# A change to a kernel

A Trainium2 kernel in Tile for eight cores. Each change is traced through the code before it is run; then its result is given, and at the end why.

## The inputs

From the reference program:

~~~python
kernel_name = 'mk_xattn_seq_d2_seqx_r8_20038a'
~~~

The reference program's inputs, by name, type and shape, before any split over the cores:

~~~text
x: bfloat16 [64, 64, 256]
ctx_2048: bfloat16 [64, 64, 256]
L0_xattn_Wg: bfloat16 [32, 64]
L0_xattn_bg: bfloat16 [32]
L0_xattn_Wtheta: bfloat16 [32, 64]
L0_xattn_btheta: bfloat16 [32]
L0_xattn_Wphi: bfloat16 [32, 64]
L0_xattn_bphi: bfloat16 [32]
L0_xattn_Wz: bfloat16 [64, 32]
L0_xattn_bz: bfloat16 [64]
L0_xattn_gamma: bfloat16 [64]
L0_xattn_beta: bfloat16 [64]
L1_xattn_ln1_w: bfloat16 [256]
L1_xattn_ln1_b: bfloat16 [256]
L1_xattn_ln2_w: bfloat16 [256]
L1_xattn_ln2_b: bfloat16 [256]
L1_xattn_maa_x: bfloat16 [256]
L1_xattn_maa_w1: bfloat16 [256, 160]
L1_xattn_maa_w2: bfloat16 [5, 32, 256]
L1_xattn_maa_stack: bfloat16 [5, 256]
L1_xattn_time_decay: bfloat16 [256]
L1_xattn_decay_w1: bfloat16 [256, 64]
L1_xattn_decay_w2: bfloat16 [64, 256]
L1_xattn_faaaa: bfloat16 [32, 8]
L1_xattn_Wr: bfloat16 [256, 256]
L1_xattn_Wk: bfloat16 [256, 256]
L1_xattn_Wv: bfloat16 [256, 256]
L1_xattn_Wg: bfloat16 [256, 256]
L1_xattn_Wo: bfloat16 [256, 256]
L1_xattn_gn_w: bfloat16 [256]
L1_xattn_gn_b: bfloat16 [256]
L1_xattn_ffn_maa_k: bfloat16 [256]
L1_xattn_ffn_maa_r: bfloat16 [256]
L1_xattn_ffn_Wk: bfloat16 [256, 256]
L1_xattn_ffn_Wr: bfloat16 [256, 256]
L1_xattn_ffn_Wv: bfloat16 [256, 256]
~~~

## The kernel

This version passes the check below.

~~~python
import ml_dtypes
import numpy as np
import concourse.bass as bass
from concourse import mybir
from concourse.kernels.custom_comms.operand import get_peer_info
from concourse.libnrt import PhysicalAddress, logical_to_physical_core_id
ALU = mybir.AluOpType
AF = mybir.ActivationFunctionType
AX = mybir.AxisListType
BF = mybir.dt.bfloat16
F32 = mybir.dt.float32
B, C, CI, E = 8, 64, 32, 256
EPS = 1e-5
GROUPS = [list(range(8))]
def input_shard_spec():
    ranks = ("core_a", "core_b", "hbm")
    return {"x": (ranks, None, None), "ctx_2048": (ranks, None, None)}
def _constants():
    p = np.arange(128)
    ident = np.eye(128)
    blk = (p[:, None] // 8 == p[None, :] // 8).astype(np.float64)
    cols = {}
    parts = []
    at = 0
    def put(name, a):
        nonlocal at
        cols[name] = (at, at + a.shape[1])
        parts.append(a)
        at += a.shape[1]
    put("ident", ident)
    put("ones", np.ones((128, 128)))
    put("mean", np.full((128, 128), 1 / 256))
    put("ctr", ident - 1 / 256)
    put("nmean", np.full((128, 128), -1 / 256))
    put("blk", blk)
    put("blkm", blk / 8)
    put("c8", ident - blk / 8)
    for d in range(8):
        put(f"ce{d}", blk * ((p[None, :] % 8 == d) - 1 / 8))
    return np.concatenate(parts, 1).astype(ml_dtypes.bfloat16), cols
def kernel(tc, ins, outs):
    nc = tc.nc
    V, S, G, T = nc.vector, nc.scalar, nc.gpsimd, nc.tensor
    mm = T.matmul
    table, cols = _constants()
    ctab = nc.inline_tensor(table, name="ctab")
    L0 = lambda n: ins["L0_xattn_" + n]
    L1 = lambda n: ins["L1_xattn_" + n]
    with tc.sbuf_pool(name="w", bufs=1) as wp:
        qbc = lambda ap: ap.rearrange("p q (b c) -> p q b c", b=B)
        def ps(shape, dtype=F32):
            return pp.tile(shape, dtype, name="mm")
        def sb(name, shape, dtype=BF):
            return wp.tile(shape, dtype, name=name)
        w0 = tc.sbuf_pool(name="w0", bufs=1)
        t0 = tc.sbuf_pool(name="t0", bufs=2)
        w0p, tp = w0.__enter__(), t0.__enter__()
        def sb0(name, shape, dtype=BF):
            return w0p.tile(shape, dtype, name=name)
        xa = sb0("xa", [128, 4, E])
        ca = sb0("ca", [128, 4, E])
        wph = sb0("wph", [32, 2, 64])
        wth = sb0("wth", [32, 2, 64])
        wg0 = sb0("wg0", [32, 2, 64])
        bph = sb0("bph", [32, 1])
        wz = sb0("wz", [64, 32])
        con = sb("con", [128, table.shape[1]])
        K = lambda n: con[:, cols[n][0] : cols[n][1]]
        dup = lambda ap: ap.unsqueeze(1).to_broadcast([32, 2, 64])
        nc.sync.dma_start(out=wph[:], in_=dup(L0("Wphi")[:, :]))
        nc.scalar.dma_start(out=wth[:], in_=dup(L0("Wtheta")[:, :]))
        nc.sync.dma_start(out=ca[:], in_=ins["ctx_2048"].rearrange("b c e -> (b c) e").rearrange("(g p) e -> p g e", p=128))
        nc.scalar.dma_start(out=con[:, 0:256], in_=ctab[:, 0:256])
        nc.sync.dma_start(out=xa[:], in_=ins["x"].rearrange("b c e -> (b c) e").rearrange("(g p) e -> p g e", p=128))
        nc.scalar.dma_start(out=bph[:], in_=L0("bphi").rearrange("(a b) -> a b", b=1))
        nc.sync.dma_start(out=wz[:], in_=L0("Wz")[:, :])
        nc.scalar.dma_start(out=wg0[:], in_=dup(L0("Wg")[:, :]))
        wraw = {}
        for i, n in enumerate(("Wv", "Wk", "Wr", "Wg", "Wo", "ffn_Wk", "ffn_Wr", "ffn_Wv")):
            wraw[n] = sb("r_" + n, [128, 2, E])
            nc.sync.dma_start(out=wraw[n][:], in_=L1(n).rearrange("(k p) e -> p k e", p=128))
        amat = sb0("amat", [128, 2, 64])
        gmat = sb0("gmat", [128, 2, 64])
        gz = sb0("gz", [128, 4, 2, 2, 66])
        V.memset(amat[:], 0.0)
        V.memset(gmat[:], 0.0)
        G.memset(gz[:, :, :, :, 64:65], 1.0)
        S.preload_act_table_set("exp_and_others")
        vr = sb("vr", [32, E])
        names = ["ln1_w", "ln1_b", "ln2_w", "ln2_b", "maa_x", "time_decay", "gn_w", "gn_b", "ffn_maa_k", "ffn_maa_r"]
        row = {n: i for i, n in enumerate(names)}
        for n, i in row.items():
            G.dma_start(out=vr[i : i + 1, :], in_=L1(n).rearrange("(a e) -> a e", a=1))
        row["u"] = 10
        G.dma_start(out=vr[10:11, :], in_=L1("faaaa").rearrange("h s -> (h s)").rearrange("(a e) -> a e", a=1))
        row["stack"] = 11
        G.dma_start(out=vr[11:16, :], in_=L1("maa_stack")[:, :])
        for j in range(2):
            G.dma_start(out=vr[16 + 8 * j : 24 + 8 * j, :], in_=ins["ctx_2048"][:, j, :])
        gb = sb("gb", [128, 2, 64])
        G.dma_start(out=gb[:, 0], in_=L0("gamma").rearrange("(a e) -> a e", a=1).to_broadcast([128, 64]))
        G.dma_start(out=gb[:, 1], in_=L0("beta").rearrange("(a e) -> a e", a=1).to_broadcast([128, 64]))
        s0 = sb("s0", [128, 2, B, 8])
        for h in range(2):
            G.dma_start(
                out=s0[:, h],
                in_=ins["ctx_2048"]
                .rearrange("b c e -> b (c e)")[:, 512 + 1024 * h : 1536 + 1024 * h]
                .rearrange("b (p d) -> p b d", d=8),
            )
        w1 = sb("w1", [128, 2, 384])
        V.memset(w1[:].bitcast(F32), 0.0)
        w2 = sb("w2", [128, 3, E])
        V.memset(w2[:].bitcast(F32), 0.0)
        oneb = sb("oneb", [128, 1], F32)
        V.memset(oneb[:], 0.0)
        for half in range(2):
            V.memset(oneb[64 * half + 32 : 64 * half + 33], 30.0)
        for h in range(2):
            nc.sync.dma_start(
                out=w1[:, h, 0:320].rearrange("p (i k) -> p i k", k=64)[:, :, 0:32],
                in_=L1("maa_w1")[128 * h : 128 * h + 128, :].rearrange("p (i k) -> p i k", k=32),
            )
        for half in range(2):
            n = 3 - half
            nc.sync.dma_start(
                out=w2[64 * half : 64 * half + 32, 0:n, :],
                in_=L1("maa_w2")[half::2].rearrange("i k e -> k i e"),
            )
            nc.sync.dma_start(
                out=w2[64 * half + 32 : 64 * half + 33, 0:n, :], in_=L1("maa_stack")[half::2].unsqueeze(0),
            )
        dw1 = sb("dw1", [128, 2, 64])
        nc.sync.dma_start(out=dw1[:], in_=L1("decay_w1").rearrange("(h p) o -> p h o", h=2))
        dw2 = sb("dw2", [65, E])
        nc.sync.dma_start(out=dw2[64:65, :], in_=L1("time_decay").rearrange("(a e) -> a e", a=1))
        nc.sync.dma_start(out=dw2[0:64, :], in_=L1("decay_w2")[:, :])
        nc.sync.dma_start(out=con[:, 256:], in_=ctab[:, 256:])
        pp0 = tc.psum_pool(name="ps0", bufs=3)
        pq0 = pp0.__enter__()
        p0 = lambda tag, shape, bufs, dtype=F32: pq0.tile(shape, dtype, name=tag, bufs=bufs)
        idle = sb0("idle", [128, 512])
        V.memset(idle[:], 0.0)
        pwarm = p0("t", [128, 512], 2)
        for i in range(10):
            mm(pwarm[:], lhsT=idle[:, 0:128], rhs=idle[:], start=True, stop=True)
        pa = p0("f", [128, 66], 4)
        mm(pa[:, 0:64], lhsT=wph[:].rearrange("k a b -> k (a b)"), rhs=wth[:, 0], start=True, stop=True)
        mm(pa[:, 64:65], lhsT=wth[:].rearrange("k a b -> k (a b)"), rhs=bph[:], start=True, stop=True)
        for j in range(2):
            V.tensor_copy(amat[64 * j : 64 * j + 64, j], pa[64 * j : 64 * j + 64, 0:64])
        qb = sb("qb", [128, 1], F32)
        V.tensor_copy(qb[:], pa[:, 64:65])
        pz = p0("f", [32, 64], 4, BF)
        T.transpose(pz[:], wz[:], K("ident")[0:64, 0:64])
        wzt = sb0("wzt", [32, 64])
        V.tensor_copy(wzt[:], pz[:])
        pm = p0("f", [128, 64], 4)
        mm(pm[:], lhsT=wg0[:].rearrange("k a b -> k (a b)"), rhs=wzt[:].rearrange("k (c q) -> k q c", q=4), start=True, stop=True)
        for j in range(2):
            V.tensor_copy(gmat[64 * j : 64 * j + 64, j], pm[64 * j : 64 * j + 64, :])
        qts = [sb0(f"qt{i}", [128, 2, E]) for i in range(2)]
        for i in range(2):
            pq = p0("f", [128, 2, E], 4)
            mm(pq[:], lhsT=amat[:].rearrange("k a b -> k (a b)"), rhs=ca[:, 2 * i : 2 * i + 2, :], start=True, stop=True)
            S.activation(qts[i][:], pq[:], AF.Identity, bias=qb[:])
        def mix(n, w, i):
            width = w.shape[2]
            cur, prv = sb(f"mc_{n}", [128, 2, width]), sb(f"mp_{n}", [128, 2, width])
            for h in range(2):
                G.tensor_scalar(cur[:, h, 0:width], w[:, h], der[:, i, h : h + 1], None, ALU.mult)
                G.tensor_scalar(prv[:, h, 0:width], w[:, h], col(n, h), None, ALU.mult)
            mixed[n] = (cur, prv)
        wys = sb("wys", [128, 2, 2, 4, 2, 4, 16])
        pstat = p0("stat", [1, 256], 1)
        pairs = B // 2
        pfs, ets = {}, {}
        def scores(g):
            pf = [p0("f", [128, 2, E], 4) for _ in range(2)]
            for h in range(2):
                for bb in range(2):
                    hp = slice(64 * bb, 64 * bb + 64)
                    mm(pf[bb][:, h], lhsT=qts[g // 2][hp, g % 2, h * 128 : h * 128 + 128], rhs=xa[hp, g, :], start=True, stop=True)
                    pfs[g, bb] = pf[bb]
        def top(g, bb):
            nm = tp.tile([128, 2], F32, name="nm", bufs=4)
            V.tensor_reduce(nm[:], pfs[g, bb][:], AX.X, ALU.max, negate=True)
            return nm
        def expo(g, bb, nm):
            et = tp.tile([128, 2, E], BF, name="et", bufs=4)
            for h in range(2):
                S.activation(et[:, h], pfs[g, bb][:, h], AF.Exp, bias=nm[:, h : h + 1])
            ets[g, bb] = et
        def values(g):
            pg = p0("t", [128, 2, 2, 128], 2)
            for gg in range(2):
                for jh in range(2):
                    mm(pg[:, gg, jh], lhsT=xa[:, g + gg, jh * 128 : jh * 128 + 128],
                       rhs=gmat[:].rearrange("k a b -> k (a b)"), start=True, stop=True)
            S.copy(gz[:, g : g + 2].rearrange("p g j b l -> p (g j) b l")[:, :, :, 0:64],
                   pg[:].rearrange("p g j (b l) -> p (g j) b l", b=2))
        def turned(g, bb):
            pt = p0("t", [128, 2, E], 2, BF)
            for jh in range(2):
                for ih in range(2):
                    T.transpose(pt[:, jh, ih * 128 : ih * 128 + 128], ets[g, bb][:, ih, jh * 128 : jh * 128 + 128], K("ident"))
            return pt
        def stats(g):
            pair = wys[:, g // 2].rearrange("p s q h b c -> p s q h (b c)")[:, :, :, :, 32 * (g % 2) : 32 * (g % 2) + 32]
            for h in range(2):
                mm(pstat[:], lhsT=K("ones")[:, 0:1], rhs=pair[:, :, :, h].rearrange("p s q n -> p (s q) n"),
                   start=g + h == 0, stop=g + h == 4)
        scores(0)
        nms = [top(0, bb) for bb in range(2)]
        values(0)
        for bb in range(2):
            expo(0, bb, nms[bb])
        scores(1)
        mixed = {}
        for g in range(pairs):
            nxt = g + 1 < pairs
            if g == 1:
                values(2)
            etts = []
            for bb in range(2):
                pt = turned(g, bb)
                if nxt:
                    nm = top(g + 1, bb)
                ett = tp.tile([128, 2, E], BF, name="ett", bufs=3)
                V.tensor_copy(ett[:], pt[:])
                etts.append(ett)
                if nxt:
                    expo(g + 1, bb, nm)
            pw = p0("w", [128, 2, 2, 65], 1)
            for bb in range(2):
                for ih in range(2):
                    for jh in range(2):
                        mm(pw[:, bb, ih, :], lhsT=etts[bb][:, jh, ih * 128 : ih * 128 + 128], rhs=gz[:, g, jh, bb, 0:65],
                           start=jh == 0, stop=jh == 1)
            if g + 2 < pairs:
                scores(g + 2)
            rc = tp.tile([128, 2, 2, 1], F32, name="rc")
            V.reciprocal(rc[:], pw[:, :, :, 64:65])
            for bb in range(2):
                V.tensor_tensor(
                    wys[:, g // 2, 0, :, :, 2 * (g % 2) + bb, :],
                    pw[:, bb, :, 0:64].rearrange("p h (q c) -> p q h c", q=4),
                    rc[:, bb].unsqueeze(1).to_broadcast([128, 4, 2, 16]), ALU.mult,
                )
            pair = wys[:, g // 2].rearrange("p s q h b c -> p s q h (b c)")[:, :, :, :, 32 * (g % 2) : 32 * (g % 2) + 32]
            S.activation(pair[:, 1], pair[:, 0], AF.Square)
            if g:
                stats(g - 1)
            if g == 1:
                vec = sb("vec", [128, 2, 32], F32)
                vst = sb("vst", [128, 2, 2, B])
                for h in range(2):
                    pv = p0("t", [128, 32], 2, BF)
                    T.transpose(pv[:], vr[:, h * 128 : h * 128 + 128], K("ident")[0:32, 0:32])
                    S.copy(vec[:, h], pv[:])
                    S.copy(vst[:, h].rearrange("p j b -> p (j b)"), pv[:, 16:32])
                col = lambda n, h, i=0: vec[:, h, row[n] + i : row[n] + i + 1]
                der = sb("der", [128, 5, 2], F32)
                for i, n in enumerate(("maa_x", "ffn_maa_k", "ffn_maa_r")):
                    G.tensor_scalar(der[:, i], vec[:, :, row[n]], -1.0, 1.0, ALU.mult, ALU.add)
                for i, n in enumerate(("gn_w", "gn_b")):
                    G.tensor_scalar(der[:, 3 + i], vec[:, :, row[n]], 0.5, None, ALU.mult)
                mix("maa_x", w1, 0)
                lnb = sb("lnb", [128, 2, 2])
                for i, n in enumerate(("ln2_b", "ln1_b")):
                    G.tensor_copy(lnb[:, i], vec[:, :, row[n]])
                    for h in range(2):
                        G.tensor_scalar(vst[:, h, i], vst[:, h, i], col(n, h), None, ALU.subtract)
                lnb2 = lnb[:, 0]
                b1x = sb("b1x", [128, 4, 2, 64])
                G.tensor_copy(b1x[:], lnb[:, 1].unsqueeze(1).unsqueeze(3).to_broadcast([128, 4, 2, 64]))
                blku = sb("blku", [128, 2, 128])
                for h in range(2):
                    G.tensor_scalar(blku[:, h], K("blk"), col("u", h), None, ALU.mult)
        stats(pairs - 1)
        epst = sb("epst", [128, 1], F32)
        G.memset(epst[:], EPS)
        onef = sb("onef", [8, 128], F32)
        G.memset(onef[:], 1.0 / (64 * 256))
        stat = sb("stat", [1, 8, 16], F32)
        V.tensor_reduce(stat[:], pstat[:].rearrange("p (m b c) -> p m c b", b=2, c=16), AX.X, ALU.add)
        every = sb("every", [8, 128], F32)
        spare = sb("spare", [1, 4], F32)
        S.activation(spare[:, 0:1], stat[:, 0, 0:1], AF.Abs_reciprocal_sqrt, bias=epst[0:1])
        with tc.collective(replica_groups=GROUPS, shared_outs=[every[:]], sems=1) as cc:
            (recv,) = cc.sems
            inc = cc.remote_dma_broadcast_einops(every[:], stat[:].rearrange("p m c -> p (m c)"), remote_sem=recv, repeat="R p f -> S (R p) f")
            cc.wait_inc(recv, inc, acquire=[every[:]])
        pp0.__exit__(None, None, None)
        psl = tc.psum_pool(name="ps", bufs=6)
        pp = psl.__enter__()
        wt = {}
        def turn(n, eng, scale=None):
            wt[n] = sb("t_" + n, [128, 2, E])
            pw = ps([128, 2, E], BF)
            for h in range(2):
                for k in range(2):
                    T.transpose(pw[:, h, k * 128 : k * 128 + 128], wraw[n][:, k, h * 128 : h * 128 + 128], K("ident"))
            if scale is not None:
                S.activation(wt[n][:], pw[:], AF.Copy, scale=scale)
            else:
                (V.tensor_copy if eng is V else S.copy)(wt[n][:], pw[:])
        xt = sb("xt", [128, 2, 4, 2, 64])
        for g in range(2):
            px = ps([128, 2, 256], BF)
            for h in range(2):
                for i in range(2):
                    T.transpose(px[:, h, i * 128 : i * 128 + 128], xa[:, 2 * g + i, h * 128 : h * 128 + 128], K("ident"))
            S.copy(xt[:, g], px[:].rearrange("p h (n q) -> p q h n", q=4))
        pcs = [pp.tile([128, 2, 256], F32, name="patt", bufs=2) for _ in range(2)]
        def centre(g, src, first):
            for h in range(2):
                mm(pcs[g][:, h], lhsT=K("ctr"), rhs=src[:, :, h], start=first and h == 0, stop=False)
                mm(pcs[g][:, h], lhsT=K("nmean"), rhs=src[:, :, 1 - h], start=False, stop=not first and h == 1)
        perm = lambda ap: ap.rearrange("p (c q) -> p q c", q=4)
        gexp = sb("gexp", [128, 4, 8, 16])
        G.tensor_copy(gexp[:], perm(gb[:, 0]).unsqueeze(2).to_broadcast([128, 4, 8, 16]))
        wyg = sb("wyg", [128, 2, 512])
        for n in ("Wv", "Wk"):
            turn(n, V)
        for g in range(2):
            V.tensor_tensor(wyg[:, g], wys[:, g, 0].rearrange("p q h b c -> p (q h b c)"),
                            gexp[:].rearrange("p q a c -> p (q a c)"), ALU.mult)
        for n in ("Wr", "Wg"):
            turn(n, V)
        pst = ps([128, 2, 64])
        mm(pst[:].rearrange("p s l -> p (s l)"), lhsT=onef[:], rhs=every[:], start=True, stop=True)
        pb = ps([128, 3])
        for o in range(3):
            for h in range(2):
                mm(pb[:, o : o + 1], lhsT=w1[:, h, 128 * o : 128 * o + 128], rhs=lnb[:, 1, h : h + 1], start=h == 0, stop=h == 1)
        for g in range(2):
            centre(g, xt[:, g], True)
        thb = sb("thb", [128, 3], F32)
        V.tensor_tensor(thb[:], pb[:], oneb[:].to_broadcast([128, 3]), ALU.add)
        mean, msq, var = (sb(f"bn{i}", [128, 64], F32) for i in range(3))
        v4 = lambda ap: ap.rearrange("p (q c) -> p q c", q=4)
        S.activation(msq[:], pst[:, 0], AF.Square)
        V.tensor_tensor(var[:], pst[:, 1], msq[:], ALU.subtract)
        rse = sb("rse", [128, 4, 8, 16])
        S.activation(rse[:], v4(var[:]).unsqueeze(2).to_broadcast([128, 4, 8, 16]), AF.Abs_reciprocal_sqrt, bias=epst[:])
        sh = sb("sh", [128, 3, 4, 16])
        S.copy(sh[:, 0], v4(pst[:, 0]))
        G.tensor_tensor(sh[:, 1], sh[:, 0], perm(gb[:, 0]), ALU.mult)
        G.tensor_tensor(sh[:, 2], sh[:, 1], rse[:, :, 0], ALU.mult)
        G.tensor_tensor(sh[:, 1], perm(gb[:, 1]), sh[:, 2], ALU.subtract)
        t0.__exit__(None, None, None)
        w0.__exit__(None, None, None)
        tpl = tc.sbuf_pool(name="t", bufs=1)
        tp = tpl.__enter__()
        vdram = nc.dram_tensor("vdram", [2, 128, 512], BF)
        fl = lambda ap: ap.rearrange("p q h n -> p (q h n)")
        tds, w4s = [], []
        for g in range(2):
            w4 = sb(f"w4{g}", [128, 4, 8, 16], F32)
            G.memset(w4[:, :, :, 0:1], 0.0)
            w4s.append(w4)
            td = sb(f"td{g}", [65, 4, 64])
            G.memset(td[64:65], 1.0)
            tds.append(td)
        fins = [sb(f"fin{g}", [128, 2, E]) for g in range(2)]
        def late_weights():
            turn("ffn_Wk", S)
            turn("ffn_Wr", S)
            for i, n in ((1, "k"), (2, "r")):
                cur, prv = sb(f"mc_{n}", [128, 2, E]), sb(f"mp_{n}", [128, 2, E])
                w, name = wt["ffn_W" + n], "ffn_maa_" + n
                for h in range(2):
                    S.activation(cur[:, h], w[:, h], AF.Copy, scale=der[:, i, h : h + 1])
                    S.activation(prv[:, h], w[:, h], AF.Copy, scale=col(name, h))
                mixed[name] = (cur, prv)
            turn("Wo", S)
            turn("ffn_Wv", S, 0.5)
            pw = ps([128, 2, E])
            for h in range(2):
                for o in range(2):
                    for k in range(2):
                        mm(pw[:, h, o * 128 : o * 128 + 128], lhsT=wraw["Wo"][:, k, h * 128 : h * 128 + 128],
                           rhs=K("ctr" if k == o else "nmean"), start=k == 0, stop=k == 1)
            S.copy(woc[:], pw[:])
            pb = ps([128, 2])
            for h in range(2):
                for k in range(2):
                    mm(pb[:, h : h + 1], lhsT=wt["ffn_Wk"][:, k, h * 128 : h * 128 + 128], rhs=lnb2[:, k : k + 1], start=k == 0, stop=k == 1)
            S.copy(kb[:], pb[:])
        kb = sb("kb", [128, 2], F32)
        woc = sb("woc", [128, 2, E])
        LOOP = ("ad", "sd", "rsd")
        def one(g):
            def t(name, shape, dtype=BF):
                return tp.tile(shape, dtype, name=f"{name}_{g}", bufs=2 if name in LOOP else 1)
            def rstd(parts, w, n):
                pvar = ps([128, n])
                for i, sq in enumerate(parts):
                    mm(pvar[:], lhsT=w, rhs=sq, start=i == 0, stop=i == len(parts) - 1)
                rs = t("rs", [128, n])
                S.activation(rs[:], pvar[:], AF.Abs_reciprocal_sqrt, bias=epst[:])
                return rs
            zs = t("zs", [128, 4, 2, 64])
            V.tensor_tensor(fl(zs[:]), wyg[:, g], rse[:].rearrange("p q a c -> p (q a c)"), ALU.mult)
            pc = pcs[g]
            centre(g, zs, False)
            yield
            sq = t("sq", [128, 2, 256])
            S.activation(sq[:], pc[:], AF.Square)
            us = t("un", [128, 2, 256])
            for h in range(2):
                V.tensor_scalar(us[:, h], pc[:, h], col("ln1_w", h), None, ALU.mult)
            rs = rstd([sq[:, 0], sq[:, 1]], K("mean"), 256)
            zc = t("zc", [128, 2, 256])
            S.copy(zc[:], pc[:])
            xp = t("xp", [128, 5, 2, 64])
            V.tensor_tensor(
                xp[:, 1:5].rearrange("p q h n -> p h q n"), us[:].rearrange("p h (q n) -> p h q n", q=4),
                rs[:].rearrange("p (q n) -> p q n", q=4).unsqueeze(1).to_broadcast([128, 2, 4, 64]), ALU.mult,
            )
            blocks = xp[:].rearrange("p q h (b c) -> p q (h b) c", b=4)
            V.tensor_copy(
                xp[:, 0].rearrange("p h (b c) -> p h b c", b=4)[:, :, :, 0:1],
                vst[:, :, 1, 4 * g : 4 * g + 4].unsqueeze(3),
            )
            V.tensor_copy(blocks[:, 0, :, 1:16], blocks[:, 4, :, 0:15])
            cur, prv = xp[:, 1:5], xp[:, 0:4]
            sx = t("sx", [128, 4, 2, 64])
            V.tensor_tensor(fl(sx[:]), fl(prv), fl(cur), ALU.subtract)
            xn = t("xn", [128, 4, 2, 64])
            G.tensor_tensor(fl(xn[:]), fl(cur), fl(b1x[:]), ALU.add)
            z = t("z", [128, 2, 4, 64])
            G.tensor_tensor(
                zs[:].rearrange("p q h (b c) -> p q (h b) c", b=4), zs[:].rearrange("p q h (b c) -> p q (h b) c", b=4),
                sh[:, 1].unsqueeze(2).to_broadcast([128, 4, 8, 16]), ALU.add,
            )
            G.tensor_tensor(z[:].rearrange("p h q n -> p q h n"), zs[:], xt[:, g], ALU.add)
            zf = lambda h: z[:, h].rearrange("p q n -> p (q n)")
            if g == 1:
                S.activation(spare[:, 2:3], rs[0:1, 0:1], AF.Exp)
            yield
            wc, wpv = mixed["maa_x"]
            th = t("th", [128, 3, 256])
            for a, b in ((1, 3), (0, 1)):
                pth = ps([128, b - a, 256])
                for o in range(a, b):
                    oo = slice(128 * o, 128 * o + 128)
                    for h in range(2):
                        mm(pth[:, o - a], lhsT=wc[:, h, oo], rhs=cur[:, :, h], start=h == 0, stop=False)
                    for h in range(2):
                        mm(pth[:, o - a], lhsT=wpv[:, h, oo], rhs=prv[:, :, h], start=False, stop=h == 1)
                for o in range(a, b):
                    S.activation(th[:, o], pth[:, o - a], AF.Tanh, bias=thb[:, o : o + 1])
            def mixed_inputs(which):
                pys = []
                for i, *_ in which:
                    py = ps([128, 4, 2, 64])
                    strip = slice(64 * (i % 2), 64 * (i % 2) + 64)
                    for h in range(2):
                        mm(py[:, :, h], lhsT=w2[strip, i // 2, h * 128 : h * 128 + 128], rhs=th[strip, i // 2], start=True, stop=True)
                    pys.append(py)
                out = []
                for (i, via, eng), py in zip(which, pys):
                    y = t(f"y{i}", [128, 4, 2, 64])
                    if via is S:
                        S.copy(y[:], py[:])
                        V.tensor_tensor(fl(y[:]), fl(y[:]), fl(sx[:]), ALU.mult)
                    else:
                        V.tensor_tensor(fl(y[:]), fl(py[:]), fl(sx[:]), ALU.mult)
                    if eng is None:
                        out.append(y)
                        continue
                    x5 = t(f"x5{i}", [128, 4, 2, 64])
                    eng.tensor_tensor(fl(x5[:]), fl(y[:]), fl(xn[:]), ALU.add)
                    out.append(x5)
                return out
            def project(x5, n):
                po = ps([128, 4, 2, 64])
                for h in range(2):
                    for k in range(2):
                        mm(po[:, :, h], lhsT=wt[n][:, k, h * 128 : h * 128 + 128], rhs=x5[:, :, k], start=k == 0, stop=k == 1)
                return po
            yield
            x5v, yw = mixed_inputs(((2, V, V), (1, S, None)))
            yield
            vt = t("vt", [128, 4, 2, 64])
            S.copy(vt[:], project(x5v, "Wv")[:])
            nc.scalar.dma_start(out=vdram[g], in_=fl(vt[:]))
            vrep = t("vrep", [128, 8, 512])
            src = vdram[g].rearrange("(h d) t -> h d t", d=8)
            for i in range(2):
                nc.sync.dma_start(
                    out=vrep[:, 4 * i : 4 * i + 4],
                    in_=src[:, 4 * i : 4 * i + 4].unsqueeze(1).to_broadcast([16, 8, 4, 512]),
                )
            pd = ps([64, 4, 64])
            for i, q in enumerate((3, 0, 2, 1)):
                for x in (xn, yw):
                    for k in range(2):
                        mm(pd[:, i], lhsT=dw1[:, k, :], rhs=x[:, q, k], start=x is xn and k == 0, stop=x is yw and k == 1)
            td = tds[g]
            S.activation(td[0:64].rearrange("p q n -> p (q n)"), pd[:].rearrange("p q n -> p (q n)"), AF.Tanh)
            x5k, x5r = mixed_inputs(((0, S, V), (3, S, G)))
            yield
            pe = ps([128, 4, 2, 64])
            for h in range(2):
                mm(pe[:, :, h], lhsT=dw2[:, h * 128 : h * 128 + 128], rhs=td[:], start=True, stop=True)
            ex = t("ex", [128, 10, 128])
            S.activation(
                ex[:, 2:10].rearrange("p (a b) n -> p a b n", a=2)[:, :, 0:2],
                pe[:].rearrange("p (a b) h n -> p a b (h n)", a=2), AF.Exp,
            )
            kt_ = t("kt", [128, 4, 2, 64])
            S.copy(kt_[:], project(x5k, "Wk")[:])
            V.tensor_tensor(ex[:, 1:5:3], ex[:, 2:4], ex[:, 6:8], ALU.add)
            V.tensor_tensor(ex[:, 8], ex[:, 6], ex[:, 7], ALU.add)
            V.tensor_tensor(ex[:, 0:6:5], ex[:, 2:4], ex[:, 8].unsqueeze(1).to_broadcast([128, 2, 128]), ALU.add)
            e4 = t("e4", [128, 8, 16])
            V.tensor_tensor(e4[:].rearrange("p a c -> p (a c)"), ex[:, 1], ex[:, 4], ALU.add)
            dc = t("dc", [128, 9, 128])
            S.activation(dc[:, 0:3], ex[:, 0:3], AF.Exp, scale=-1.0)
            w4 = w4s[g]
            S.activation(w4[:, :, :, 1:16], e4[:, :, 0:15].unsqueeze(1).to_broadcast([128, 4, 8, 15]), AF.Exp, scale=-1.0)
            S.activation(dc[:, 3:9], ex[:, 3:9], AF.Exp, scale=-1.0)
            q128 = lambda x: x[:].rearrange("p q h n -> p q (h n)")
            kv, vv = q128(kt_), q128(vt)
            kd = t("kd", [128, 4, 128])
            G.tensor_copy(kd[:, 3], kv[:, 3])
            V.tensor_tensor(kd[:, 0:3], kv[:, 0:3], dc[:, 0:3], ALU.mult)
            kdf = kd[:].rearrange("p q n -> p (q n)")
            def outer(i):
                ad = t("ad", [128, 4, 4, 128])
                for j in range(2):
                    V.tensor_tensor(
                        ad[:, 2 * j : 2 * j + 2].rearrange("p d q n -> p d (q n)"), vrep[:, 4 * i + 2 * j : 4 * i + 2 * j + 2],
                        kdf.unsqueeze(1).to_broadcast([128, 2, 512]), ALU.mult,
                    )
                pu = ps([128, 4, 8, 16])
                for q in range(4):
                    mm(pu[:, :, :, 1:16], lhsT=K("ident"),
                       rhs=ad[:, :, q].rearrange("p d (a c) -> p d a c", c=16)[:, :, :, 0:15], start=q == 0, stop=q == 3)
                mm(pu[:, :, :, 0].rearrange("p d (h b) -> p d h b", h=2), lhsT=K("ident"),
                   rhs=s0[:, :, 4 * g : 4 * g + 4, 4 * i : 4 * i + 4].rearrange("p h b d -> p d h b"), start=True, stop=True)
                return pu
            def scan(pu):
                sd = t("sd", [128, 4, 128])
                V.tensor_tensor_scan(
                    sd[:].rearrange("p d n -> p (d n)"), w4[:].rearrange("p d a c -> p (d a c)"),
                    pu[:].rearrange("p d a c -> p (d a c)"), 0.0, ALU.mult, ALU.add,
                )
                return sd
            yield
            rt_ = t("rt", [128, 4, 2, 64])
            S.copy(rt_[:], project(x5r, "Wr")[:])
            rv = q128(rt_)
            (x5g,) = mixed_inputs(((4, S, G),))
            yield
            pu0 = outer(0)
            yield
            rd = t("rd", [128, 4, 128])
            G.tensor_copy(rd[:, 0], rv[:, 0])
            V.tensor_tensor(rd[:, 1:4], rv[:, 1:4], dc[:, 3:6], ALU.mult)
            lag = [t(f"lag{l}", [128, 4 - l, 128]) for l in range(4)]
            V.tensor_tensor(lag[0][:], rv, kv, ALU.mult)
            V.tensor_tensor(lag[1][:], rv[:, 1:4], kv[:, 0:3], ALU.mult)
            G.tensor_tensor(lag[2][:], rv[:, 2:4], kv[:, 0:2], ALU.mult)
            for i in range(2):
                G.tensor_tensor(lag[2][:, i], lag[2][:, i], dc[:, 7 - i], ALU.mult)
            G.tensor_tensor(lag[3][:, 0], rv[:, 3], kv[:, 0], ALU.mult)
            G.tensor_tensor(lag[3][:, 0], lag[3][:, 0], dc[:, 8], ALU.mult)
            sds = [scan(pu0)]
            yield
            po = project(x5g, "Wg")
            tg = t("tg", [128, 4, 2, 64])
            S.activation(tg[:], po[:], AF.Tanh, scale=0.5)
            gs = t("gs", [128, 4, 2, 64])
            V.scalar_tensor_tensor(fl(gs[:]), fl(tg[:]), 1.0, fl(po[:]), ALU.add, ALU.mult)
            gw, gbt = t("y4", [128, 4, 2, 64]), t("gbt", [128, 2, 4, 64])
            pu1 = outer(1)
            if g == 1:
                S.activation(spare[:, 1:2], tg[0:1, 0, 0, 0:1], AF.Abs_reciprocal_sqrt, bias=epst[0:1])
            yield
            patt = pp.tile([128, 4, 128], F32, name="patt", bufs=2)
            for l in range(4):
                pl = ps([128, 4 - l, 128])
                if l:
                    mm(pl[:], lhsT=K("blk"), rhs=lag[l][:], start=True, stop=True)
                else:
                    for h in range(2):
                        hs = slice(64 * h, 64 * h + 64)
                        mm(pl[:, :, hs], lhsT=blku[:, h], rhs=lag[0][:, :, hs], start=True, stop=True)
                lv = t(f"lv{l}", [128, 4 - l, 128])
                if l < 2:
                    S.copy(lv[:], pl[:])
                    V.tensor_tensor(lv[:], lv[:], vv[:, 0 : 4 - l], ALU.mult)
                else:
                    V.tensor_tensor(lv[:], pl[:], vv[:, 0 : 4 - l], ALU.mult)
                mm(patt[:, l:4], lhsT=K("c8"), rhs=lv[:], start=l == 0, stop=False)
            sds.append(scan(pu1))
            yield
            for i in range(2):
                sd = sds[i]
                r2 = t("rsd", [128, 2, 4, 128])
                V.tensor_tensor(r2[:], rd[:].unsqueeze(1).to_broadcast([128, 2, 4, 128]),
                                sd[:, 0:2].unsqueeze(2).to_broadcast([128, 2, 4, 128]), ALU.mult)
                rest = []
                for j, eng in ((2, G), (3, V)):
                    r1 = t(f"rs{j}", [128, 4, 128])
                    eng.tensor_tensor(r1[:], rd[:], sd[:, j].unsqueeze(1).to_broadcast([128, 4, 128]), ALU.mult)
                    rest.append(r1)
                for j, rhs in ((0, r2[:, 0]), (1, r2[:, 1]), (3, rest[1][:]), (2, rest[0][:])):
                    mm(patt[:], lhsT=K(f"ce{4 * i + j}"), rhs=rhs, start=False, stop=i == 1 and j == 2)
                if i == 0:
                    yield
            for h in range(2):
                S.activation(gw[:, :, h], gs[:, :, h], AF.Copy, scale=der[:, 3, h : h + 1])
                S.activation(gbt[:, h], gs[:, :, h], AF.Copy, scale=der[:, 4, h : h + 1])
            yield
            pa2 = patt[:].rearrange("p q n -> p (q n)")
            sq = t("sq", [128, 2, 256])
            ga, ag = t("y3", [128, 4, 2, 64]), t("ag", [128, 2, 4, 64])
            halves = [slice(256 * i, 256 * i + 256) for i in range(2)]
            for c in halves:
                S.activation(sq[:, c.start // 256], pa2[:, c], AF.Square)
            V.tensor_tensor(fl(ga[:]), pa2, fl(gw[:]), ALU.mult)
            pvs = []
            for c in halves:
                pv = ps([128, 256])
                mm(pv[:], lhsT=K("blkm"), rhs=sq[:, c.start // 256], start=True, stop=True)
                pvs.append(pv)
            flat = lambda x, k: x[:, k].rearrange("p q n -> p (q n)")
            px = ps([128, 2, 256])
            for h in range(2):
                hs = slice(h * 128, h * 128 + 128)
                mm(px[:, h], lhsT=K("ident"), rhs=zc[:, h], start=h == 0, stop=False)
                for k in range(2):
                    mm(px[:, h], lhsT=woc[:, k, hs], rhs=flat(gbt, k), start=False, stop=False)
            yield
            for i in range(2):
                rs = t(f"rg{i}", [128, 256])
                S.activation(rs[:], pvs[i][:], AF.Abs_reciprocal_sqrt, bias=epst[:])
                V.tensor_tensor(
                    ag[:, :, 2 * i : 2 * i + 2].rearrange("p h q n -> p q h n"), ga[:, 2 * i : 2 * i + 2],
                    rs[:].rearrange("p (q h n) -> p q h n", q=2, h=2), ALU.mult,
                )
            yield
            for h in range(2):
                for k in range(2):
                    mm(px[:, h], lhsT=woc[:, k, h * 128 : h * 128 + 128], rhs=flat(ag, k), start=False, stop=h + k == 2)
            sq = t("sq", [128, 2, 256])
            S.activation(sq[:], px[:], AF.Square)
            us = t("un", [128, 2, 256])
            for h in range(2):
                V.tensor_scalar(us[:, h], px[:, h], col("ln2_w", h), None, ALU.mult)
            pv = ps([128, 256])
            for h in range(2):
                mm(pv[:], lhsT=K("mean"), rhs=sq[:, h], start=h == 0, stop=h == 1)
            tok = lambda ap, j: ap[:, 128 * j : 128 * j + 128]
            agf = t("x53", [128, 4, 2, 64])[:].rearrange("p (a b) h n -> p a b h n", a=2).rearrange("p a b h n -> p a (b h n)").rearrange("p a (q n) -> p a q n", q=4)
            G.tensor_tensor(agf, ag[:], gbt[:], ALU.add)
            as_tok = lambda x: x[:].rearrange("p (j b) h n -> p j (b h n)", j=2)
            p2b = as_tok(t("y0", [128, 4, 2, 64]))
            rs = t("rs", [128, 256])
            S.activation(rs[:], pv[:], AF.Abs_reciprocal_sqrt, bias=epst[:])
            if g == 1:
                S.activation(spare[:, 3:4], rs[0:1, 0:1], AF.Tanh)
            yield
            xp2 = t("xp2", [128, 2, 5, 64])
            xf = xp2[:].rearrange("p h q n -> p h (q n)")
            V.tensor_tensor(xf[:, :, 64:320], us[:], rs[:].unsqueeze(1).to_broadcast([128, 2, 256]), ALU.mult)
            b2 = xp2[:].rearrange("p h q (b c) -> p h q b c", b=4)
            V.tensor_copy(b2[:, :, 0, :, 0:1], vst[:, :, 0, 4 * g : 4 * g + 4].unsqueeze(3))
            V.tensor_copy(b2[:, :, 0, :, 1:16], b2[:, :, 4, :, 0:15])
            cur2 = lambda h: xf[:, h, 64:320]
            prv2 = lambda h: xf[:, h, 0:256]
            yield
            kc, kp = mixed["ffn_maa_k"]
            kk = t("kk", [128, 2, 256])
            for h in range(2):
                pk = ps([128, 256])
                hs = slice(h * 128, h * 128 + 128)
                for k in range(2):
                    mm(pk[:], lhsT=kc[:, k, hs], rhs=cur2(k), start=k == 0, stop=False)
                for k in range(2):
                    mm(pk[:], lhsT=kp[:, k, hs], rhs=prv2(k), start=False, stop=k == 1)
                S.activation(kk[:, h], pk[:], AF.Relu, bias=kb[:, h : h + 1])
                V.tensor_tensor(kk[:, h], kk[:, h], kk[:, h], ALU.mult)
            yield
            p2x = ps([128, 2, E])
            for j in range(2):
                for k in range(2):
                    mm(p2x[:, j, k * 128 : k * 128 + 128], lhsT=tok(zf(k), j), rhs=K("ident"), start=j + k == 0, stop=False)
                for k in range(2):
                    mm(p2x[:, j], lhsT=tok(flat(agf, k), j), rhs=wt["Wo"][:, k, :], start=False, stop=j + k == 2)
            S.copy(p2b, p2x[:])
            rc_, rp_ = mixed["ffn_maa_r"]
            tr = as_tok(t("y1", [128, 4, 2, 64]))
            for j in range(2):
                pr = ps([128, E])
                for k in range(2):
                    mm(pr[:], lhsT=lnb2[:, k : k + 1].to_broadcast([128, 128]), rhs=wt["ffn_Wr"][:, k, :], start=k == 0, stop=False)
                    mm(pr[:], lhsT=tok(cur2(k), j), rhs=rc_[:, k, :], start=False, stop=False)
                    mm(pr[:], lhsT=tok(prv2(k), j), rhs=rp_[:, k, :], start=False, stop=k == 1)
                S.activation(tr[:, j], pr[:], AF.Tanh, scale=0.5)
            yield
            fin = fins[g]
            uu = as_tok(t("y2", [128, 4, 2, 64]))
            for j in range(2):
                pf = ps([128, E])
                for k in range(2):
                    mm(pf[:], lhsT=tok(kk[:, k], j), rhs=wt["ffn_Wv"][:, k, :], start=k == 0, stop=k == 1)
                V.scalar_tensor_tensor(uu[:, j], tr[:, j], 1.0, pf[:], ALU.add, ALU.mult)
                V.tensor_tensor(fin[:, j], uu[:, j], p2b[:, j], ALU.add)
        runs = [one(0), one(1)]
        order = [0, 1, 0, 1] + [0] * 2 + [0, 1] * 16 + [1] * 2
        for at, g in enumerate(order):
            next(runs[g], None)
            if at == 22:
                late_weights()
        allf = [tp.tile([128, 8, 2 * E], BF, name=f"allf{g}") for g in range(2)]
        orow = outs[0].rearrange("b l e -> (b l) e").rearrange("(r g n t q) e -> g q t n r e", r=8, g=2, t=2, q=2)
        with tc.collective(replica_groups=GROUPS, shared_outs=[a[:] for a in allf], sems=2) as cc:
            for arm in tc.SwitchCoreId([mybir.EngineType.Pool, mybir.EngineType.SP], n=128):
                rank = arm.logical % 8
                first = arm.logical - rank
                peers = [PhysicalAddress.from_phys(logical_to_physical_core_id(first + r)) for r in range(8)]
                to = get_peer_info(arm.pa, peers[0])
                total = sum(get_peer_info(p, peers[0]).peer_dma_mask.bit_count() for p in peers)
                for g in range(2):
                    cc.remote_dma(
                        allf[g][:, rank], fins[g][:].rearrange("p t e -> p (t e)"), remote_sem=cc.sems[g],
                        pid=to.peer_pid, routing_id=to.peer_routing_id, dma_engine_mask=to.peer_dma_mask,
                    )
                if rank == 0:
                    for g in range(2):
                        cc.wait_inc(cc.sems[g], total, acquire=[allf[g][:]])
                        for q in range(2):
                            for i in range(2):
                                nc.sync.dma_start(
                                    out=orow[g, q, i], in_=allf[g][64 * q : 64 * q + 64, :, i * E : i * E + E],
                                )
        psl.__exit__(None, None, None)
        tpl.__exit__(None, None, None)
~~~

## The check

Each version is built for the chip and then run in the instruction-level simulator with its race detector on. The run must end, and the outputs must be finite and agree with the reference within bounds. A version can fail by a data race, a semaphore race, a deadlock, NaN or inf, wrong values, a read of memory that it has not written, or a refusal by the build. The simulator fills memory that was never written with NaN and refuses most reads of bytes that still belong to an earlier tile. Tile gives a tile its slot at its first write; tiles of one tag take their slots in the order in which the code first writes them, while other ready work may be reordered; a deadlock over slots is found when the kernel is built.

## Change 1, to the kernel above

~~~diff
--- before.py
+++ after.py
@@ -713,10 +713,10 @@
                 V.scalar_tensor_tensor(uu[:, j], tr[:, j], 1.0, pf[:], ALU.add, ALU.mult)
                 V.tensor_tensor(fin[:, j], uu[:, j], p2b[:, j], ALU.add)
         runs = [one(0), one(1)]
-        order = [0, 1, 0, 1] + [0] * 2 + [0, 1] * 16 + [1] * 2
+        order = [0, 1, 0, 1] + [0] * 4 + [0, 1] * 14 + [1] * 4
         for at, g in enumerate(order):
             next(runs[g], None)
-            if at == 22:
+            if at == 24:
                 late_weights()
         allf = [tp.tile([128, 8, 2 * E], BF, name=f"allf{g}") for g in range(2)]
         orow = outs[0].rearrange("b l e -> (b l) e").rearrange("(r g n t q) e -> g q t n r e", r=8, g=2, t=2, q=2)
~~~

### Trace

1. The diff has one hunk with two altered lines. `order` changes from `[0] * 2 + [0, 1] * 16 + [1] * 2` to `[0] * 4 + [0, 1] * 14 + [1] * 4`, which moves the trace order of all segments of `one(0)` and `one(1)`. With that order move the PSUM tags `mm` (bufs 6) and `patt` (bufs 2). The trigger for `late_weights()` changes from `at == 22` to `at == 24`. That function writes `wt["ffn_Wk"]`, `wt["ffn_Wr"]`, `wt["Wo"]`, `wt["ffn_Wv"]`, `mixed["ffn_maa_k"]`, `mixed["ffn_maa_r"]`, `woc` and `kb`. No shape, semaphore or bank index changes.

2. Do both generators still run to their end? `one` has 19 `yield`s on its path (one of them under `if i == 0`), so 20 segments, numbered 0 to 19. Before the change, run 0 got 2 + 2 + 16 = 20 calls and run 1 got 2 + 16 + 2 = 20. Now run 0 gets 2 + 4 + 14 = 20 and run 1 gets 2 + 14 + 4 = 20. Both `fins` are fully written, so this closes.

3. The segments by their first work: 0 `zs`; 1 `sq`, `xp`, `z`; 2 `th`; 3 `x5v, yw`; 4 `vt`, `vrep`, `td`, `x5k`; 5 `pe`, `dc`; 6 `rt`, `x5g`; 7 `pu0`; 8 `rd`, `lag`; 9 `tg`, `pu1`; 10 `patt`, `lv`; 11 the first trip of `for i in range(2)` with `r2`; 12 its second trip with `gw`, `gbt`; 13 `ga`, `pvs`, `px`; 14 `ag`; 15 the rest of `px`; 16 `xp2`; 17 `kk`; 18 `p2x`, `tr`; 19 `fin`.

4. Where does `late_weights()` fall in the old order? Run 0 is called at 0, 2, 4, 5 and then at 6, 8, ..., 22. Through 22 that is 4 + 9 = 13 calls, so segments 0 to 12 are done and segment 13 follows at 24. The weights are traced just before segment 13.

5. In the new order run 0 is called at 0, 2, 4, 5, 6, 7 and then at 8, 10, ..., 22, 24. Through 7 it has 6 calls (segments 0 to 5). At 8 it runs segment 6, at 16 segment 10, at 22 segment 13, at 24 segment 14. Only then does `if at == 24` call `late_weights()`. Run 1 has by then done 2 + 8 = 10 calls, segments 0 to 9.

6. Does segment 13 read something that `late_weights()` makes? It issues `mm(px[:, h], lhsT=woc[:, k, hs], rhs=flat(gbt, k), start=False, stop=False)`. The name `woc` exists, since `woc = sb("woc", [128, 2, E])` stands before `runs`, so Python raises nothing. The only write is `S.copy(woc[:], pw[:])` inside `late_weights()`. At 22 that write has not been traced: run 0 reads all of `woc` two positions earlier.

7. Could the scheduler still put the copy first? Dependencies follow the traced accesses; a read traced before a write gives the later write an ordering after the read, not before it. No earlier write of `woc` exists, and a tile gets its slot only at its first write. So the four matmuls of run 0 read bytes nobody wrote under that tile.

8. The other products that the segments read: `mixed["ffn_maa_k"]` and `kb` are first read there in segment 17, `wt["Wo"]`, `wt["ffn_Wr"]` and `mixed["ffn_maa_r"]` in 18, `wt["ffn_Wv"]` in 19. Run 0 reaches 17 at 30, after 24, so these are written in time. Run 1 reaches its segment 13 at 31, also after the copy.

9. PSUM slots: is `patt` blocked? `pcs[0]` has its last reader in segment 1 of run 0, so run 0's `patt` at 16 has a slot; run 1's at 25 follows the end of `pcs[1]` in its segment 1. In `mm`, run 0's `px` stays open from 22 to 26 while `pu1` of run 1 and the transients of `late_weights()` pass through the remaining slots. No cycle shows among the printed lines.

10. Ranking: the early read of `woc` holds on every schedule and comes before any effect on the outputs. The forecast is a refusal of a read of memory never written; NaN in `px` would only be its consequence if the read were let through.

Verdict before the run: it reads memory that it has not written, or goes out of bounds (chance of passing: 2 in 100).

### Result

The version read memory that it had not written, or went out of bounds.

~~~text
concourse.bass_interp.WorkerFailure: Worker process crashed during simulation: 1 (exit code 1), 2 (exit code 1), 3 (exit code 1), 4 (exit code 1), 5 (exit code 1), 6 (exit code 1), 7 (exit code 1), 8 (exit code 1)
Worker 1 raised RuntimeError: Attempt to read data for sbuf tensor woc_567 (id: 99) accessed memory that's uninitialized
(The other workers' errors are in this exception's `raised`, and on stderr.)
~~~

## Trying a fix

Step 6 found it: the message's uninitialized `woc_567` is the `woc` that segment 13 of run 0 reads at 22, before `if at == 24` traces its only write. A repair must trace `late_weights()` before 22; 21 does that while keeping the new `order`.

~~~diff
--- before.py
+++ after.py
@@ -717,5 +717,5 @@
         for at, g in enumerate(order):
             next(runs[g], None)
-            if at == 24:
+            if at == 21:
                 late_weights()
         allf = [tp.tile([128, 8, 2 * E], BF, name=f"allf{g}") for g in range(2)]
~~~

`S.copy(woc[:], pw[:])` now precedes segment 13 of run 0 at 22 and of run 1 at 31; all other late products are read later still. At 21 run 1 has just traced its scan of `pu0`, so no `mm` tile stays open across the helper. From 23, two `pvs`, `px` and `po`, then `pu1` in place of `po`, need four of six slots. The remaining risk is a slot cycle or race that the crash hid, which looks small. Chance of passing: 93 in 100.

The patched version passed the check.

The run confirms that tracing `late_weights()` at 21 removes the read of unwritten bytes, with no slot cycle behind it; the patched version was not run on a chip. It cures the fault by putting the write of `woc` before its first read. The crash could hide a race but not a slot cycle, since a deadlock over slots would have stopped the build; what stayed open was a slot cycle that the call at 21 itself might bring. "A repair must trace `late_weights()` before 22" is too wide: with the new `order` and segment 13 as it stands, only the part that makes `woc` must be. The new `order` stays; the move of the call to 24 is given up. No other place needs mending.

## Why change 1 failed

The deciding rule comes from the code together with the tracing order: a read cannot depend on a write traced after it, and Tile orders such a write behind the read. Before the change the call at 22 stood ahead of segment 13 of run 0 at 24, which protected the same lines. A chip would be harmed too: the bytes would not hold the weights, so the `gbt` term in run 0's `px` would be wrong (not run).

The trace in hindsight. No step that decides the case is false. Step 1 overstates when it says that all segments move: run 0's segments 0 to 4 and run 1's segments 0, 1 and 17 to 19 keep their positions. Steps 5 and 6 decide the case, and step 7 closes the escape by rescheduling; their counts hold on a recount. Step 9's question about PSUM slots is settled for the call at 24 as well: a deadlock over slots is found when the kernel is built, and this version was built and stopped only in the simulation, at the read. The patched version settles it for the call at 21.

To carry over. When interleaved generators are re-ordered and a helper is triggered at a position number, recompute the position at which each consumer segment now runs and check that it comes after the helper that writes its operand.
